# A change to a kernel

A Trainium2 kernel in raw Bass. Each change is traced through the code before it is run; then its result is given, and at the end why.

## The inputs

From the reference program:

~~~python
kernel_name = 'mk_gps_d1_gnn_r8_f77bd2'
~~~

The reference program's inputs, by name, type and shape:

~~~text
x: float32 [6250, 256]
src: int32 [106250]
dst: int32 [106250]
L0_gnn_W: float32 [8, 256, 32]
L0_gnn_bW: float32 [8, 32]
L0_gnn_a_src: float32 [8, 32]
L0_gnn_a_dst: float32 [8, 32]
L0_gnn_a_bias: float32 [8]
L0_mix_wq: float32 [256, 256]
L0_mix_wk: float32 [256, 256]
L0_mix_wv: float32 [256, 256]
L0_mix_wo: float32 [256, 256]
L0_mix_bo: float32 [256]
L0_mix_ln_k_g: float32 [64]
L0_mix_ln_k_b: float32 [64]
L0_mix_ln_v_g: float32 [64]
L0_mix_ln_v_b: float32 [64]
L0_ffn_Wg: float32 [256, 8]
L0_ffn_bg: float32 [8]
L0_ffn_W1: float32 [8, 256, 1024]
L0_ffn_b1: float32 [8, 1024]
L0_ffn_W2: float32 [8, 1024, 256]
L0_ffn_b2: float32 [8, 256]
~~~

## The kernel

This version passes the check below. Parts that the changes do not touch are left out, as marked.

~~~python
from contextlib import ExitStack
import concourse.bass as bass
from concourse import mybir
F32 = mybir.dt.float32
BF16 = mybir.dt.bfloat16
I32 = mybir.dt.int32
ALU = mybir.AluOpType
ACT = mybir.ActivationFunctionType
AX = mybir.AxisListType
MAXOP = bass.bass_isa.ReduceOp.max
P = 128
N = 6250
D = 256
KD = D // P
NT = 50
NP = NT * P
NPAIR = NT // 2
H, DH = 8, 32
ROW = D + H
WCOL = D + 2 * H
MH, MD = 4, 64
E_REAL = 2 * 50000 + N
EC = 832
EP = EC * P
HC = 32
NHIST = EC // (2 * HC)
WIN = 24
SG = 2
NG = WIN // SG
WSTEP, WLEN = 16, 40
NWROW = (EP - WLEN) // WSTEP + 1
WT = 10
NBUCK = 64
BT = 512 // NBUCK
NE, HID = 8, 1024
XROW = D + NE + 1
NOWHERE = 1 << 20
SPLIT = 9
FC = HID // P
TT = 256
XT = 58
TAIL = N - (N // P) * P
TAIL_T = N // P
EPS = 1e-5
ALPHA = 0.2
LOW, LOWER = -1e29, -1e30
assert NPAIR * 2 == NT and E_REAL <= EP and EC == NHIST * 2 * HC and TAIL_T == NT - 2
class Chain:
    def __init__(self, eng, sem):
        self.eng, self.sem, self.base, self.n = eng, sem, 0, 0
    def step(self, ins):
        self.n += 1
        ins.then_inc(self.sem, 1)
    def wait(self, upto=None):
        self.eng.wait_ge(self.sem, self.base + (self.n if upto is None else upto))
    def link(self, ins):
        self.step(ins)
        self.wait()
    def at(self, base):
        self.base, self.n = base, 0
def gps_layer(nc, x, src, dst, dst_next, gW, gbW, gas, gad, gab, wkvT, wq, woT, bo, lng, lnb, lncol,
              Wg, bg, W1, b1, W2, b2, out):
    ctx = ExitStack()
    def sb(name, shape, dt=F32):
        return ctx.enter_context(nc.sbuf_tensor(name, shape, dt))
    def sem(name):
        return ctx.enter_context(nc.semaphore(name))
    def dram(name, shape, dt=F32):
        return nc.dram_tensor(name, shape, dt, kind="Internal").ap()
    with ctx:
# ... lines 71 to 74 left out
        s2_tab = dram("s2_tab", (NP, H))
# ... lines 76 to 82 left out
        gath = sb("gath", [P, 2, WIN, ROW])
# ... lines 84 to 102 left out
        bg_b = sb("bg_b", [P, NE])
        ordn = sb("ordn", [P, NT, 4], I32)
        deg = sb("deg", [P, NT])
        rowp = sb("rowp", [P, NT])
        small = sb("small", [P, 4, NT])
        ranki = sb("ranki", [P, NT], I32)
        mxrem = sb("mxrem", [P, NT])
        winr = sb("winr", [P, NT], I32)
# ... lines 111 to 115 left out
        gmask = sb("gmask", [P, NT])
        gcumf = sb("gcumf", [P, 2, NPAIR])
        gbase = sb("gbase", [P, 2, NPAIR], I32)
        slots = sb("slots", [P, NT], I32)
        scumf = sb("scumf", [P, 2, NPAIR])
        scum = sb("scum", [P, 2, NPAIR], I32)
        nextra = sb("nextra", [P, 1], I32)
        vare = sb("vare", [P, 2])
        idx = sb("idx", [P, NT + 2, WIN], I32)
        idx_x = sb("idx_x", [P, NT + 2, WIN], I32)
        idxs = sb("idxs", [P, 2, WIN], I32)
        basei = sb("basei", [P, 2], I32)
        s2st = sb("s2st", [P, 2, H])
        rankst = sb("rankst", [P, 2], I32)
        fallf = sb("fallf", [P, 2])
        falls = sb("falls", [P, 1], I32)
        meta = sb("meta", [P, 2, NE + 1])
        metao = sb("metao", [P, 2, NE + 1])
        m_all = sb("m_all", [P, NT, H])
        den_all = sb("den_all", [P, NT, H])
        s2_all = sb("s2_all", [P, NT, H])
        stats = sb("stats", [P, 2, 6])
        mv = sb("mv", [P, 2, 2])
        rs = sb("rs", [P, 2, 2])
        kvr = sb("kvr", [P, 2, 2, 8])
        ez = sb("ez", [P, WIN, H])
# ... lines 142 to 151 left out
        def carve(area, spans):
            at, parts = spans["start"], []
            for n in spans["sizes"]:
                parts.append(area[:, at:at + n])
                at += n
            assert at <= area.shape[1], at
            return parts
# ... lines 159 to 173 left out
        xn, xTs, whs, kvs, kvq = carve(g, dict(start=4000, sizes=[2 * D, 2 * D, 2 * WCOL, 4 * D, 4 * D]))
        xn = xn.rearrange("p (b d) -> p b d", b=2)
        xTs = xTs.rearrange("p (k n) -> p k n", k=KD)
        whs = whs.rearrange("p (b c) -> p b c", b=2)
# ... lines 178 to 205 left out
        w1s, w2s, b1s, b2s, xs_s, xTe, hT = carve(
            g, dict(start=0, sizes=[2 * KD * HID, 2 * FC * D, 2 * FC, 2 * D, 2 * XROW, 2 * KD * TT, FC * TT]))
        w1s = w1s.rearrange("p (s k f) -> p s k f", s=2, k=KD)
        w2s = w2s.rearrange("p (s c n) -> p s c n", s=2, c=FC)
        b1s = b1s.rearrange("p (s c) -> p s c", s=2)
        b2s = b2s.rearrange("p (s n) -> p s n", s=2)
        xs_s = xs_s.rearrange("p (a d) -> p a d", a=2)
        xTe = xTe.rearrange("p (b k n) -> p b k n", b=2, k=KD)
        hT = hT.rearrange("p (c n) -> p c n", c=FC)
        ysb = shared[:, 0:2 * D].rearrange("p (a d) -> p a d", a=2)
        bank = [ctx.enter_context(nc.psum_tensor(f"bank{i}", [P, 512], F32)) for i in range(8)]
        S = {}
        for name in """consts pool_step dve_step dve_end passed act_step weights_in edges_in
            order_seen order_red order_known sort_in next_in sort_step sort_free sort_key sort_ps cur_in sort_placed sort_sent sorted
            hist_oh hist_used deg_ready rowp_ps ohd_ready cnt_ps cnt_used rank_ready ord_stored ord_in win_done
            mx_ready mx_done whs_free bases_free var_ready rstd_ready xn_ready tp_ready xT_ready wh_ps wh_ready
            s2_ready s2_sent s2_free s2_in kv_ps sq_ready kvar_ready krs_ready kn_ready kv_done kvd_ready t1_ps t1_ready
            mix_ps mix_ready mw_in mxs_ready base_ps base_copied base_ready tables_ready lwin_ready lwin_in idx_step
            x_ready x_win_in x_idx_ready x_pass x_done l_ready basei_ready g_blank slots_filled
            y_step lg_done lg_copied v2_ready r2_ready xn2_ready xn2_copied tp2_ready xTr_ready lg_ps x1_sent
            m01_ready pre_ps gap_ready gexp_ready slot_ready bounds_ready xs_blank xs_done xs_in xte_ps xte_ready
            h_ps h_ready y_ps y_ready ys_done ys_free""".split():
            S[name] = sem(name)
        for pass_ in ("x", "l"):
            for name in "f_in ex_in f_ready ex_ready accf_ready acc_ps unit".split():
                S[pass_, name] = sem(f"{pass_}_{name}")
            for name in "idxs_ready gath_in prod".split():
                S[pass_, name] = [sem(f"{pass_}_{name}_a"), sem(f"{pass_}_{name}_b")]
        for name in """wh_stored base_stored baseg_in ew_in ew_used""".split():
            S[name] = [sem(name + "_a"), sem(name + "_b")]
        def apart(eng):
            eng.sem_inc(S["passed"], 1)
        block = ctx.enter_context(nc.Block())
        NLOAD = 16
        unit_bound = NPAIR * (EP // WIN)
        @block.sync
        def _(sp):
            sp.dma_start(bcol, dst.rearrange("(p j) -> p j", j=EC)).then_inc(S["edges_in"], 16)
            sp.dma_start(dnext, dst_next.rearrange("(p j) -> p j", j=EC)).then_inc(S["edges_in"], 16)
            w = lambda o, i: sp.dma_start(o, i).then_inc(S["weights_in"], 16)
            w(wcat[:, :, 0:D], gW.rearrange("(k p) c -> p k c", p=P))
            w(avec[:, 0, :], gas.partition_broadcast(P))
# ... lines 248 to 262 left out
            sp.dma_start(wo_s, woT.rearrange("(k p) c -> p k c", p=P)).then_inc(S["mw_in"], 16)
            sp.wait_ge(S["consts"], 1)
            for i in range(XT // 2):
                sp.dma_start(xs_tab[i * 2 * TT:(i + 1) * 2 * TT, :].rearrange("(a p) c -> p a c", p=P),
# ... lines 267 to 269 left out
            with sp.If(unsorted > 0):
                sp.dma_start(srcc, src.rearrange("(p j) -> p j", j=EC)).then_inc(S["sort_in"], 16)
                sp.dma_start(dstc, dst.rearrange("(p j) -> p j", j=EC)).then_inc(S["sort_in"], 16)
                sp.dma_start(next_tab[0:NP, :].rearrange("(t p) c -> p t c", p=P), ordn[:, :, :]).then_inc(S["next_in"], 16)
                sp.dma_start(next_tab[NP:NP + 1, :], winr[0:1, 0:4]).then_inc(S["next_in"], 16)
                sp.wait_ge(S["win_done"], 16)
                sp.wait_ge(S["sorted"], 1)
                sp.dma_start(win_tab, bass.AP(src_tab.tensor, 0, [[WSTEP, NWROW], [1, WLEN]])).then_inc(S["win_done"], 16)
            sp.wait_ge(S["ord_stored"], 16 * NT)
            sp.dma_start(ordn[:, :, :], ord_tab.rearrange("(t p) c -> p t c", p=P)).then_inc(S["ord_in"], 16)
            sp.sem_inc(S["whs_free"], 1)
            with sp.Fori(0, NPAIR) as i:
                sp.wait_ge(S["wh_ready"], i + 1)
                for b in range(2):
                    sp.dma_start(wh_tab[bass.ds(i * (2 * P) + b * P, P), :], whs[:, b, 0:ROW]).then_inc(S["wh_stored"][b], 16)
                for b in range(2):
                    sp.wait_ge(S["wh_stored"][b], i * 16 + 16)
                sp.sem_inc(S["whs_free"], 1)
            sp.wait_ge(S["s2_sent"], 16 * NT)
            sp.dma_start(s2_all[:, :, :], s2_tab.rearrange("(t p) h -> p t h", p=P)).then_inc(S["s2_in"], 16)
            sp.sem_inc(S["bases_free"], 1)
            with sp.Fori(0, NPAIR) as i:
                sp.wait_ge(S["base_ready"], i + 1)
                for b in range(2):
                    sp.dma_start(base_tab[bass.ds(i * (2 * P) + b * P, P), :], base_s[:, b, :]).then_inc(S["base_stored"][b], 16)
                for b in range(2):
                    sp.wait_ge(S["base_stored"][b], i * 16 + 16)
                sp.sem_inc(S["bases_free"], 1)
            sp.wait_ge(S["bounds_ready"], 1)
            sp.wait_ge(S["slots_filled"], 1)
            ntile = sp.value_load(ebnd[0:1, 1, NE - 1:NE], min_val=1, max_val=XT - 1)
            sp.dma_start(xs_s, xs_tab[0:TT, :].rearrange("(a p) c -> p a c", p=P)).then_inc(S["xs_in"], 16)
# ... lines 302 to 305 left out
        def _(pool):
            def gather(o, table, index):
                return pool.indirect_dma_start(out=o, out_offset=None, in_=table,
                                               in_offset=bass.IndirectOffsetOnAxis(ap=index, axis=0))
            def scatter(table, index, i, **more):
                return pool.indirect_dma_start(out=table, out_offset=bass.IndirectOffsetOnAxis(ap=index, axis=0),
                                               in_=i, in_offset=None, **more)
            pc = Chain(pool, S["pool_step"])
            pc.step(pool.memset(ident[:, :], 0.0))
            pc.step(pool.memset(ltf[:, :], 1.0))
# ... lines 316 to 319 left out
            pc.step(pool.memset(blank[:, XROW - 1:XROW].bitcast(I32), NOWHERE))
            pc.step(pool.iota(iota_i[:, :], pattern=[[1, P]], base=0, channel_multiplier=0))
            pc.link(pool.iota(node_i[:, :], pattern=[[P, NT]], base=0, channel_multiplier=1))
            pc.step(pool.affine_select(out=ident[:, :], in_=ident[:, :], compare_op=ALU.not_equal, fill=1.0,
                                       base=0, pattern=[[-1, P]], channel_multiplier=1))
            pc.step(pool.affine_select(out=ltf[:, :], in_=ltf[:, :], compare_op=ALU.is_gt, fill=0.0,
                                       base=0, pattern=[[1, P]], channel_multiplier=-1))
            pc.link(pool.tensor_copy(iota_f[:, :], iota_i[:, :]))
            pool.tensor_copy(ltb[:, :], ltf[:, :]).then_inc(S["consts"], 1)
            pool.wait_ge(S["order_seen"], 1)
            pool.partition_all_reduce(fallf[:, 1:2], fallf[:, 0:1], P, MAXOP).then_inc(S["order_red"], 1)
            pool.wait_ge(S["order_known"], 1)
            unsorted = pool.value_load(falls[0:1, 0:1], min_val=0, max_val=1)
            with pool.If(unsorted > 0):
                pool.wait_ge(S["next_in"], 32)
                pool.sem_inc(S["sort_free"], 1)
                with pool.Fori(0, EC) as j:
                    pool.wait_ge(S["sort_key"], j + 1)
                    apart(pool)
                    gather(cur, next_tab, key).then_inc(S["cur_in"], 16)
                    pool.wait_ge(S["sort_placed"], j + 1)
                    apart(pool)
                    scatter(next_tab, key, cur).then_inc(S["sort_sent"], 16)
                    scatter(src_tab, place, edge_src).then_inc(S["sort_sent"], 16)
                    pool.wait_ge(S["sort_sent"], j * 32 + 32)
                    pool.sem_inc(S["sort_free"], 1)
                pool.sem_inc(S["sorted"], 1)
            pool.wait_ge(S["rank_ready"], 1)
            for t in range(NT):
                scatter(ord_tab, ranki[:, t:t + 1], ordn[:, t, :]).then_inc(S["ord_stored"], 16)
            def first_phase(i):
                pool.wait_ge(S["s2_ready"], i + 1)
                apart(pool)
                for b in range(2):
                    scatter(s2_tab, rankst[:, b:b + 1], s2st[:, b, :]).then_inc(S["s2_sent"], 16)
                pool.wait_ge(S["s2_sent"], i * 32 + 32)
                pool.sem_inc(S["s2_free"], 1)
            pool.sem_inc(S["s2_free"], 1)
            with pool.Fori(0, SPLIT) as i:
                first_phase(i)
            pool.wait_ge(S["mx_ready"], 1)
            pool.partition_all_reduce(mxrem[:, :], deg[:, :], P, MAXOP).then_inc(S["mx_done"], 1)
            with pool.Fori(SPLIT, NPAIR) as i:
                first_phase(i)
            for b in range(2):
                pool.wait_ge(S["wh_stored"][b], 16 * NPAIR)
            def rows(p, i, b):
                n = pool.value_load(slots[0:1, bass.ds(i * 2 + b, 1)], min_val=1, max_val=WIN)
                for k in range(WIN):
                    with pool.If(n > k):
                        gather(gath[:, b, k, :], wh_tab, idxs[:, b, k:k + 1]).then_inc(S[p, "gath_in"][b], 16)
            pool.wait_ge(S["tables_ready"], 1)
            pool.wait_ge(S["kv_done"], NPAIR + 2)
            pool.wait_ge(S["kn_ready"], NT)
            pool.memset(g, 0.0).then_inc(S["g_blank"], 1)
            pool.wait_ge(S["g_blank"], 1)
            with pool.If(unsorted > 0):
                pool.wait_ge(S["win_done"], 32)
                apart(pool)
            pool.wait_ge(S["win_done"], 16)
            pool.wait_ge(S["lwin_ready"], 1)
            for t in range(NT):
                gather(wina[:, t, :], win_tab, winr[:, t:t + 1]).then_inc(S["lwin_in"], 16)
            nx = pool.value_load(nextra[0:1, 0:1], min_val=0, max_val=EP // WIN)
            with pool.If(nx > 0):
                with pool.Fori(0, nx) as w:
                    pool.wait_ge(S["x_ready"], w + 1)
                    apart(pool)
                    lo = pool.value_load(ctl[0:1, 0:1], min_val=0, max_val=unit_bound)
                    npr = pool.value_load(ctl[0:1, 3:4], min_val=1, max_val=NPAIR)
                    ngr = pool.value_load(ctl[0:1, 2:3], min_val=1, max_val=NT // WT)
                    for gr in range(NT // WT):
                        with pool.If(ngr > gr):
                            for t in range(gr * WT, (gr + 1) * WT):
                                gather(wina[:, t, :], win_tab, winr[:, t:t + 1]).then_inc(S["x_win_in"], 16)
                    pool.wait_ge(S["x_idx_ready"], w + 1)
                    apart(pool)
                    with pool.Fori(0, npr) as i:
                        for b in range(2):
                            pool.wait_ge(S["x", "idxs_ready"][b], i + lo + 1)
                            rows("x", i, b)
                    pool.wait_ge(S["x_done"], w + 1)
                    apart(pool)
            pool.wait_ge(S["l_ready"], 1)
            for b in range(2):
                pool.wait_ge(S["base_stored"][b], 16 * NPAIR)
            with pool.Fori(0, NPAIR) as i:
# ... lines 407 to 409 left out
                pool.wait_ge(S["basei_ready"], i + 1)
                apart(pool)
                for b in range(2):
                    gather(baseg[:, b, :], base_tab, basei[:, b:b + 1]).then_inc(S["baseg_in"][b], 16)
            def x1_out(lo, hi):
                for t in range(lo, hi):
                    scatter(out, ordn[:, t, 0:1], x_all[:, t, :], bounds_check=N - 1, oob_is_err=False).then_inc(S["x1_sent"], 16)
            pool.wait_ge(S["lg_done"], 1)
            x1_out(0, NT // 3)
# ... lines 419 to 439 left out
        def _(act):
            def root(o, i, ready):
                nc.scalar.activation(o, i, ACT.Sqrt).then_inc(ready, 1)
            act.wait_ge(S["var_ready"], 1)
            root(rs[:, :, 1], rs[:, :, 0], S["rstd_ready"])
            def evacuate(i, first=False):
                act.wait_ge(S["tp_ready"], i + 1)
                if not first:
                    act.wait_ge(S["kv_ps"], i * 2)
                pair = bank[5][:, :].rearrange("p (k n) -> p k n", k=KD)
                nc.scalar.copy(xTs, pair).then_inc(S["xT_ready"], 1)
                nc.scalar.copy(xT_all[:, :, bass.ds(i * (2 * P), 2 * P)], pair).then_inc(S["xT_ready"], 1)
            def spreads(i, more=True):
                for b in range(2):
                    act.wait_ge(S["kv_ps"], i * 2 + (b + 1))
                    nc.scalar.activation(kvq[:, b, :], bank[2 + b][:, :], ACT.Square).then_inc(S["sq_ready"], 1)
                if more:
                    act.wait_ge(S["var_ready"], i + 2)
                    root(rs[:, :, 1], rs[:, :, 0], S["rstd_ready"])
                act.wait_ge(S["kvar_ready"], i + 1)
                root(kvr[:, 1, :, :], kvr[:, 0, :, :], S["krs_ready"])
            evacuate(0, True)
# ... lines 462 to 470 left out
            def exponentials(p, u, b):
                act.wait_ge(S[p, "f_in"], u * 2 + (b + 1))
                nc.scalar.activation(es[:, 3, :], es[:, 2, :], ACT.Exp).then_inc(S[p, "f_ready"], 1)
                act.wait_ge(S[p, "ex_in"], u * 2 + (b + 1))
                nc.scalar.activation(ez[:, :, :], ez[:, :, :], ACT.Exp).then_inc(S[p, "ex_ready"], 1)
# ... lines 476 to 490 left out
            def x1_root(i):
                act.wait_ge(S["v2_ready"], i + 1)
                root(rs[:, :, 1], rs[:, :, 0], S["r2_ready"])
            def x1_out(i):
                act.wait_ge(S["xn2_ready"], i + 1)
                nc.scalar.copy(xrow_all[:, bass.ds(i * 2, 2), 0:D], xn2s).then_inc(S["xn2_copied"], 1)
                act.wait_ge(S["tp2_ready"], i + 1)
                nc.scalar.copy(xTr, bank[5][:, :].rearrange("p (k n) -> p k n", k=KD)).then_inc(S["xTr_ready"], 1)
                act.wait_ge(S["xn2_copied"], i + 1)
                act.wait_ge(S["lg_ps"], i + 1)
                nc.scalar.copy(logit[:, bass.ds(i * 2, 2), :], bank[6][:, 0:2 * NE].rearrange("p (b e) -> p b e", b=2)
                               ).then_inc(S["lg_copied"], 1)
# ... lines 503 to 513 left out
            def weights(e, s):
                ew = lambda o, i: act.dma_start(o, i).then_inc(S["ew_in"][s], 16)
                ew(w1s[:, s, :, :], W1[bass.ds(e * D, D), :].rearrange("(k p) f -> p k f", p=P))
                ew(w2s[:, s, :, :], W2[bass.ds(e * HID, HID), :].rearrange("(c p) n -> p c n", p=P))
                ew(b1s[:, s, :], b1[bass.ds(e * P, P), :])
                ew(b2s[:, s, :], b2[bass.ds(e, 1), :].to_broadcast([P, D]))
# ... lines 520 to 523 left out
            def expert(ep, s):
                lo = act.value_load(ebnd[0:1, 0, bass.ds(ep * 2 + s, 1)], min_val=0, max_val=XT - 2)
                hi = act.value_load(ebnd[0:1, 1, bass.ds(ep * 2 + s, 1)], min_val=1, max_val=XT - 1)
                act.wait_ge(S["ew_in"][s], ep * 64 + 64)
                with act.Fori(lo, hi) as i:
                    for c in range(FC):
                        act.wait_ge(S["h_ps"], i * FC + (c + 1))
                        nc.scalar.activation(hT[:, c, :], bank[c % 4][:, 0:TT], ACT.Gelu,
                                             bias=b1s[:, s, c:c + 1]).then_inc(S["h_ready"], 1)
# ... lines 533 to 540 left out
        def _(v):
# ... lines 542 to 544 left out
            def inner_sum(o, i):
                return reduce(o, i, AX.X, ALU.add)
            v.wait_ge(S["edges_in"], 32)
            ch.link(tt(dfall, bcol, dnext, ALU.is_gt))
            ch.link(reduce(fallf[:, 0:1], dfall, AX.X, ALU.max))
            v.sem_inc(S["order_seen"], 1)
            v.wait_ge(S["consts"], 1)
            ch.link(ts(acol, bcol, 7, None, ALU.arith_shift_right))
            ch.link(ts(bcol, bcol, P - 1, None, ALU.bitwise_and))
# ... lines 554 to 630 left out
            v.sem_inc(S["rank_ready"], 1)
            v.wait_ge(S["weights_in"], 16 * NLOAD)
            for s in range(2):
                tmp = kvq[:, :, s * D:(s + 1) * D]
# ... lines 635 to 647 left out
            def x_rows(i):
                return lambda b: x_all[:, bass.ds(i * 2 + b, 1), :].rearrange("p o d -> p (o d)")
            def first_phase(i, now=True, ahead=True):
                if ahead:
                    for b in range(2):
                        ch.step(nc.vector.bn_stats(stats[:, b, :], x_rows(i + 1)(b)))
                    stats_in = ch.n
                if now:
                    v.wait_ge(S["wh_ps"], i + 1)
                    v.wait_ge(S["whs_free"], i + 1)
                    for b in range(2):
                        ch.step(tt(whs[:, b, :], bank[b][:, 0:WCOL], bias1, ALU.add))
                    wh_out = ch.n
                if ahead:
                    ch.wait(stats_in)
                    apart(v)
                    for b in range(2):
                        ch.step(nc.vector.bn_aggr(mv[:, b, :], stats[:, b, :]))
                    aggregated = ch.n
                if now:
                    for b in range(2):
                        v.wait_ge(S["sq_ready"], i * 2 + (b + 1))
                        ch.step(inner_sum(kvr[:, 0, b, :], kvq[:, b, :].rearrange("p (h d) -> p h d", d=MD)))
                    summed = ch.n
                if ahead:
                    ch.wait(aggregated)
                    ch.step(ts(vare[:, :], mv[:, :, 1], EPS, None, ALU.add))
                    var_in = ch.n
                if now:
                    ch.wait(wh_out)
                    v.sem_inc(S["wh_ready"], 1)
                    v.wait_ge(S["s2_free"], i + 1)
                    ch.step(copy(s2st[:, :, :], whs[:, :, ROW:WCOL]))
                    copy(rankst[:, :], ranki[:, bass.ds(i * 2, 2)]).then_inc(S["s2_ready"], 1)
                    ch.wait(summed)
                    ch.step(ts(kvr[:, 0, :, :], kvr[:, 0, :, :], 1.0 / MD, EPS, ALU.mult, ALU.add))
                    kvar_in = ch.n
                if ahead:
                    ch.wait(var_in)
                    nc.vector.reciprocal(rs[:, :, 0], vare[:, :]).then_inc(S["var_ready"], 1)
                if now:
                    ch.wait(kvar_in)
                    nc.vector.reciprocal(kvr[:, 0, :, :], kvr[:, 0, :, :]).then_inc(S["kvar_ready"], 1)
                if ahead:
                    v.wait_ge(S["rstd_ready"], i + 2)
                    if now:
                        v.wait_ge(S["tp_ready"], i + 1)
                    for b in range(2):
                        last = ts(xn[:, b, :], x_rows(i + 1)(b), mv[:, b, 0:1], rs[:, b, 1:2], ALU.subtract, ALU.mult)
                    last.then_inc(S["xn_ready"], 1)
                if now:
                    v.wait_ge(S["krs_ready"], i + 1)
                    v.wait_ge(S["kv_done"], i + 1)
                    for b in range(2):
                        tt(kvs[:, b, :].rearrange("p (h d) -> p h d", d=MD), bank[2 + b][:, :].rearrange("p (h d) -> p h d", d=MD),
                           kvr[:, 1, b, :].unsqueeze(2).to_broadcast([P, 8, MD]), ALU.mult).then_inc(S["kn_ready"], 1)
            first_phase(-1, now=False)
            start, per = ch.base + ch.n, 11
            with v.Fori(0, SPLIT) as i:
                ch.at(i * per + start)
                first_phase(i)
                assert ch.n == per, ch.n
            ch.at(start + SPLIT * per)
            v.wait_ge(S["ord_in"], 16)
            ch.step(copy(rowp[:, :], ordn[:, :, 1]))
            ch.step(copy(deg[:, :], ordn[:, :, 2]))
            ch.step(ts(valid[:, :], ordn[:, :, 0], float(N), None, ALU.is_lt))
            ch.step(nc.vector.memset(m_all[:, :, :], LOW))
            ch.step(nc.vector.memset(den_all[:, :, :], 0.0))
            ch.step(nc.vector.memset(ctlf[:, :], 0.0))
            ch.wait()
            v.sem_inc(S["mx_ready"], 1)
            def windows(c):
                c.link(copy(starti[:, :], rowp[:, :]))
                c.step(ts(winr[:, :], starti[:, :], WSTEP.bit_length() - 1, None, ALU.arith_shift_right))
                for n in range(4):
                    c.step(ts(bits[:, n, :], starti[:, :], n, 1, ALU.arith_shift_right, ALU.bitwise_and))
                c.wait()
                c.link(ts(winr[:, :], winr[:, :], NWROW - 1, None, ALU.min))
            def shifted(c, lo, n_tiles, o):
                tiles = slice(lo, lo + n_tiles)
                cur, other, width = wina, winb, WLEN
                for n in (3, 2, 1, 0):
                    width -= 1 << n
                    to = other[:, tiles, 0:width] if n else o[:, tiles, 0:WIN]
                    take = width if n else WIN
                    c.link(copy(to, cur[:, tiles, 0:take]))
                    apart(v)
                    c.link(nc.vector.copy_predicated(to, bits[:, n, tiles].unsqueeze(2).to_broadcast([P, n_tiles, take]),
                                                     cur[:, tiles, (1 << n):(1 << n) + take]))
                    cur, other = other, cur
                apart(v)
            def slot_groups(c):
                c.link(ts(small[:, 2, :], mxrem[:, :], 1.0, float(WIN), ALU.max, ALU.min))
                c.step(copy(slots[:, :], small[:, 2, :]))
                c.link(ts(small[:, 0, :], small[:, 2, :], float(SG - 1), None, ALU.add))
                c.link(copy(groups[:, :], small[:, 0, :]))
                c.link(ts(groups[:, :], groups[:, :], SG.bit_length() - 1, None, ALU.arith_shift_right))
            def running_sums(c, of_groups, of_slots):
                by_buffer = lambda a: a.rearrange("p (i b) -> p b i", b=2)
                for b in range(2):
                    for sums, at, of in ((gcumf, 5, of_groups), (scumf, 7, of_slots)):
                        c.step(scan(sums[:, b, :], onesf[:, 0:NPAIR], by_buffer(of)[:, b, :], ctlf[:, at + b:at + b + 1], ALU.mult, ALU.add))
                c.wait()
                c.step(copy(ctlf[:, 5:7], gcumf[:, :, NPAIR - 1]))
                c.step(copy(ctlf[:, 7:9], scumf[:, :, NPAIR - 1]))
                c.step(copy(scum[:, :, :], scumf[:, :, :]))
                c.step(tt(gbase[:, :, :], gcumf[:, :, :], by_buffer(groups[:, :]), ALU.subtract))
            windows(ch)
            v.sem_inc(S["lwin_ready"], 1)
            v.wait_ge(S["mx_done"], 1)
            ch.link(reduce(ctlf[:, 3:4], mxrem[:, :], AX.X, ALU.max))
            ch.link(ts(ctlf[:, 3:4], ctlf[:, 3:4], (WIN - 1) / 2 - WIN, 1.0 / WIN, ALU.add, ALU.mult))
            ch.link(ts(ctlf[:, 3:4], ctlf[:, 3:4], 0.0, None, ALU.max))
            ch.link(copy(nextra[:, :], ctlf[:, 3:4]))
            start = ch.base + ch.n
            with v.Fori(SPLIT, NPAIR - 1) as i:
                ch.at(i * per + (start - SPLIT * per))
                first_phase(i)
            ch.at(start + (NPAIR - 1 - SPLIT) * per)
            first_phase(NPAIR - 1, ahead=False)
            v.wait_ge(S["s2_in"], 16)
            ch.wait()
            v.sem_inc(S["tables_ready"], 1)
            v.wait_ge(S["mw_in"], 32)
            v.wait_ge(S["kv_done"], NPAIR + 2)
            per_head = lambda a: a.unsqueeze(1).to_broadcast([P, MH, MD])
            kv, aside = [base_s[:, i, :].rearrange("p (h d) -> p h d", h=MH) for i in range(2)]
            ch.step(nc.vector.memset(kvd, 0.0))
            ch.step(copy(ksum[:, :], bank[7][:, 0:2]))
            ch.link(tt(kv, bank[4][:, 0:D].rearrange("p (h d) -> p h d", h=MH), per_head(lngb[:, 0, 1, :]), ALU.mult))
            for j in range(2):
                ch.step(ts(aside[:, 2 * j:2 * j + 2, :], lngb[:, 1, 1, :].unsqueeze(1).to_broadcast([P, 2, MD]), ksum[:, j:j + 1], None, ALU.mult))
            ch.wait()
# ... lines 782 to 792 left out
            ch.wait()
            v.sem_inc(S["kvd_ready"], 1)
            v.wait_ge(S["t1_ps"], 1)
            ch.link(copy(t1, bank[6][:, :].rearrange("p (k c) -> p k c", k=2)))
            v.sem_inc(S["t1_ready"], 1)
            v.wait_ge(S["mix_ps"], 1)
            ch.link(copy(mixw[:, :, :], bank[7][:, :].rearrange("p (k c) -> p k c", k=2)))
            v.sem_inc(S["mix_ready"], 1)
            start, per = ch.base + ch.n, 5
            with v.Fori(0, NPAIR) as i:
                ch.at(i * per + start)
                v.wait_ge(S["base_ps"], i + 2)
                for b in range(2):
                    ch.step(tt(t1[:, b, :], bank[b][:, 0:D], bo_b[:, :], ALU.add))
                ch.wait()
                v.sem_inc(S["base_copied"], 1)
                v.wait_ge(S["bases_free"], i + 1)
                for b in range(2):
                    ch.step(tt(base_s[:, b, :], t1[:, b, :], x_rows(i)(b), ALU.add))
                ch.wait()
                v.sem_inc(S["base_ready"], 1)
                ch.step(copy(x_all[:, bass.ds(i * 2, 2), :], zeros[:, :].unsqueeze(1).to_broadcast([P, 2, D])))
                assert ch.n == per, ch.n
            ch.at(start + NPAIR * per)
            v.wait_ge(S["lwin_in"], 16 * NT)
            shifted(ch, 0, NT, idx)
            UNIT = 14
            def stage(p, i, b, index):
                copy(idxs[:, b, :], index[:, bass.ds(i * 2 + b, 1), :].rearrange("p o k -> p (o k)")
                     ).then_inc(S[p, "idxs_ready"][b], 1)
            def attend(p, cu, i, u, b, meanwhile=None):
                cu.at(u * (2 * UNIT) + b * UNIT)
                t = i * 2 + b
                one = lambda a: a[:, bass.ds(t, 1), :].rearrange("p o h -> p (o h)")
                ngath = v.value_load(scum[0:1, b, bass.ds(i, 1)], min_val=1, max_val=NT * EP)
                v.wait_ge(S[p, "gath_in"][b], ngath * 16)
                cu.step(ts(pen[:, :], iota_f[:, 0:WIN], deg[:, bass.ds(t, 1)], LOWER, ALU.is_ge, ALU.mult))
                cu.link(tt(ez[:, :, :], gath[:, b, :, D:ROW], s2_all[:, bass.ds(t, 1), :].to_broadcast([P, WIN, H]), ALU.add))
                cu.link(nc.vector.scalar_tensor_tensor(ez[:, :, :], ez[:, :, :], ALPHA, ez[:, :, :], ALU.mult, ALU.max))
                cu.link(tt(ez[:, :, :], ez[:, :, :], pen[:, :].unsqueeze(2).to_broadcast([P, WIN, H]), ALU.add))
# ... lines 833 to 862 left out
            def next_stage(p, i, b, n, index):
                if isinstance(i, int):
                    stage(p, i + 1, b, index)
                else:
                    with v.If(i < n - 1):
                        stage(p, i + 1, b, index)
            cx, ci, cu = Chain(v, S["x_pass"]), Chain(v, S["idx_step"]), Chain(v, S["x", "unit"])
            PASS, IDX = 38, 8
# ... lines 871 to 935 left out
            def nodes(i):
                copy(basei[:, :], ordn[:, bass.ds(i * 2, 2), 0]).then_inc(S["basei_ready"], 1)
            def x1_rows(i):
                ce.at(i * per)
# ... lines 940 to 961 left out
            def x1_norm(i):
                ce.at(i * per + (per - 2))
                v.wait_ge(S["r2_ready"], i + 1)
                v.wait_ge(S["lg_copied"], i + 1)
                for b in range(2):
                    ce.step(ts(xn2s[:, b, :], x_rows(i)(b), mv[:, b, 0:1], rs[:, b, 1:2], ALU.subtract, ALU.mult))
                ce.wait()
                v.sem_inc(S["xn2_ready"], 1)
                assert ce.n == 2, ce.n
            def l_pair(i, first=False):
                def between_a():
                    x1_rows(i - 1)
                    nodes(i)
                attend("l", cl, i, i, 0, None if first else between_a)
                next_stage("l", i, 0, NPAIR, idx)
                attend("l", cl, i, i, 1, None if first else lambda: x1_norm(i - 1))
                next_stage("l", i, 1, NPAIR, idx)
# ... lines 979 to 1059 left out
            def tokens_in(i, par):
                v.wait_ge(S["xs_in"], i * 16 + 16)
                copy(meta[:, :, :], xs_s[:, :, D:XROW])
                v.wait_ge(S["xte_ps"], i + 1)
                copy(xTe[:, bass.ds(par, 1), :, :].rearrange("p o k n -> p (o k) n"),
                     bank[6][:, :].rearrange("p (k n) -> p k n", k=KD)).then_inc(S["xte_ready"], 1)
# ... lines 1066 to 1089 left out
        def _(pe):
            mm = nc.tensor.matmul
            pe.wait_ge(S["consts"], 1)
            zb = zeros[:, :].bitcast(BF16)[:, 0:NT]
            mm(bank[0][:, 0:NT], onesb[:, :], zb, start=True, stop=False)
# ... lines 1095 to 1123 left out
            pe.sem_inc(S["kv_done"], 1)
            def kv_outer(i, rows=(P, P)):
                for b in range(2):
                    if rows[b]:
                        pe.wait_ge(S["kn_ready"], i * 2 + (b + 1))
                        for j in range(2):
                            keys = kvs[0:rows[b], b, j * P:(j + 1) * P]
                            mm(bank[4][:, j * P:(j + 1) * P], keys, kvs[0:rows[b], b, D + j * P:D + (j + 1) * P], start=False, stop=False)
                            mm(bank[7][:, j:j + 1], keys, onesf[0:rows[b], 0:1], start=False, stop=False)
                        last = mm(bank[6][:, 0:D], onesf[0:rows[b], :], kvs[0:rows[b], b, D:2 * D], start=False, stop=False)
                last.then_inc(S["kv_done"], 1)
            def first_phase(i, first=False):
                pe.wait_ge(S["xn_ready"], i + 1)
                if not first:
                    pe.wait_ge(S["xT_ready"], i * 2)
                for k in range(KD):
                    for b in range(2):
                        last = nc.tensor.transpose(bank[5][:, k * 2 * P + b * P:k * 2 * P + (b + 1) * P],
                                                   xn[:, b, k * P:(k + 1) * P], ident[:, :])
                last.then_inc(S["tp_ready"], 1)
                pe.wait_ge(S["xT_ready"], i * 2 + 1)
                if not first:
                    pe.wait_ge(S["wh_ready"], i)
                for b in range(2):
                    for k in range(KD):
                        last = mm(bank[b][:, 0:WCOL], xTs[:, k, b * P:(b + 1) * P], wcat[:, k, :], start=(k == 0), stop=(k == KD - 1))
                last.then_inc(S["wh_ps"], 1)
                if not first:
                    pe.wait_ge(S["kn_ready"], i * 2)
                for b in range(2):
                    for k in range(KD):
                        last = mm(bank[2 + b][:, :], xTs[:, k, b * P:(b + 1) * P], wkv[:, k, :], start=(k == 0), stop=(k == KD - 1))
                    last.then_inc(S["kv_ps"], 1)
            first_phase(0, True)
            with pe.Fori(1, NPAIR) as i:
# ... lines 1159 to 1161 left out
            for at in (bank[4][:, 0:D], bank[7][:, 0:2], bank[6][:, 0:D]):
                last = mm(at, ident[:, :], zeros[:, 0:at.shape[1]], start=False, stop=True)
            last.then_inc(S["kv_done"], 1)
            pe.wait_ge(S["mw_in"], 32)
            pe.wait_ge(S["kvd_ready"], 1)
            for j in range(2):
                last = mm(bank[6][:, j * D:(j + 1) * D], kvd[:, j, :], wq_s[:, j, :], start=True, stop=True)
            last.then_inc(S["t1_ps"], 1)
            pe.wait_ge(S["t1_ready"], 1)
            for k in range(KD):
                for j in range(2):
# ... lines 1173 to 1176 left out
            def mixed(i, first=False):
                pe.wait_ge(S["mxs_ready"], i + 1)
                if not first:
                    pe.wait_ge(S["base_copied"], i)
                for b in range(2):
                    for k in range(KD):
                        last = mm(bank[b][:, 0:D], mxs[:, k, b * P:(b + 1) * P], mixw[:, k, :], start=(k == 0), stop=(k == KD - 1))
                last.then_inc(S["base_ps"], 1)
# ... lines 1185 to 1187 left out
            def slot_sums(p, i, u, b):
                ng = pe.value_load(groups[0:1, bass.ds(i * 2 + b, 1)], min_val=1, max_val=NG)
                nprod = pe.value_load(gbase[0:1, b, bass.ds(i, 1)], min_val=0, max_val=NT * EP)
                pe.wait_ge(S[p, "accf_ready"], u * 2 + (b + 1))
                mm(bank[b][:, 0:D], ident[:, :], accf[:, :], start=True, stop=False)
                for q in range(NG):
                    with pe.If(ng > q):
                        pe.wait_ge(S[p, "prod"][b], nprod + (q + 1))
                        for k in range(q * SG, (q + 1) * SG):
                            mm(bank[b][:, 0:D], ident[:, :], gath[:, b, k, 0:D], start=False, stop=False)
                mm(bank[b][:, 0:D], ident[:, :], zeros[:, :], start=False, stop=True).then_inc(S[p, "acc_ps"], 1)
# ... lines 1199 to 1212 left out
            def gate(i):
                pe.wait_ge(S["xn2_ready"], i + 1)
                for k in range(KD):
                    for b in range(2):
                        last = nc.tensor.transpose(bank[5][:, k * 2 * P + b * P:k * 2 * P + (b + 1) * P],
                                                   xn2s[:, b, k * P:(k + 1) * P], ident[:, :])
                last.then_inc(S["tp2_ready"], 1)
                pe.wait_ge(S["xTr_ready"], i + 1)
                for b in range(2):
                    for k in range(KD):
                        last = mm(bank[6][:, b * NE:(b + 1) * NE], xTr[:, k, b * P:(b + 1) * P], wg_s[:, k, :], start=(k == 0), stop=(k == KD - 1))
                last.then_inc(S["lg_ps"], 1)
# ... lines 1225 to 1234 left out
            def tokens_in(i, first=False):
                pe.wait_ge(S["xs_in"], i * 16 + 16)
                if not first:
                    pe.wait_ge(S["xte_ready"], i)
                for k in range(KD):
                    for a in range(2):
                        last = nc.tensor.transpose(bank[6][:, k * TT + a * P:k * TT + (a + 1) * P],
                                                   xs_s[:, a, k * P:(k + 1) * P], ident[:, :])
                last.then_inc(S["xte_ps"], 1)
# ... lines 1244 to 1251 left out
                    def up(i, c):
                        pe.wait_ge(S["h_ready"], i * FC + (c + 1))
                        for k in range(KD):
                            last = mm(bank[c % 4][:, 0:TT], w1s[:, s, k, c * P:(c + 1) * P],
                                      xTe[:, bass.ds(i % 2, 1), k, :].rearrange("p o n -> p (o n)"), start=(k == 0), stop=(k == KD - 1))
                        last.then_inc(S["h_ps"], 1)
                    def down(i, c):
                        pe.wait_ge(S["h_ready"], i * FC + (c + 5))
                        for a in range(2):
                            last = mm(bank[4 + a][:, 0:D], hT[:, c, a * P:(a + 1) * P], w2s[:, s, c, :], start=(c == 0), stop=(c == FC - 1))
                        if c == FC - 1:
                            last.then_inc(S["y_ps"], 1)
# ... lines 1264 to 1275 left out
def kernel(x, src, dst, L0_gnn_W, L0_gnn_bW, L0_gnn_a_src, L0_gnn_a_dst, L0_gnn_a_bias, L0_mix_wq, L0_mix_wk, L0_mix_wv,
# ... lines 1277 to 1283 left out
    arrays = {
# ... lines 1285 to 1299 left out
        "lncol": a(np.tile(np.stack([np.asarray(L0_mix_ln_k_g), np.asarray(L0_mix_ln_k_b)], axis=1), (P // MD, 1))),
# ... lines 1301 to 1308 left out
    args = [nc.dram_tensor(f"in_{n}", v.shape, mybir.dt.from_np(v.dtype), kind="ExternalInput").ap() for n, v in arrays.items()]
    out = nc.dram_tensor("out", (N, D), F32, kind="ExternalOutput").ap()
# ... lines 1311 to 1314 left out
~~~

## The check

Each version is built for the chip and then run in the instruction-level simulator with its race detector on. The run must end, and the outputs must be finite and agree with the reference within bounds. A version can fail by a data race, a semaphore race, a deadlock, NaN or inf, wrong values, a read of memory that it has not written, or a refusal by the build. The simulator fills memory that was never written with NaN and refuses most reads of bytes that still belong to an earlier tile.

## Change 1, to the kernel above

~~~diff
--- before.py
+++ after.py
@@ -125,8 +125,6 @@
         idx_x = sb("idx_x", [P, NT + 2, WIN], I32)
         idxs = sb("idxs", [P, 2, WIN], I32)
         basei = sb("basei", [P, 2], I32)
-        s2st = sb("s2st", [P, 2, H])
-        rankst = sb("rankst", [P, 2], I32)
         fallf = sb("fallf", [P, 2])
         falls = sb("falls", [P, 1], I32)
         meta = sb("meta", [P, 2, NE + 1])
@@ -215,11 +213,11 @@
         ysb = shared[:, 0:2 * D].rearrange("p (a d) -> p a d", a=2)
         bank = [ctx.enter_context(nc.psum_tensor(f"bank{i}", [P, 512], F32)) for i in range(8)]
         S = {}
-        for name in """consts pool_step dve_step dve_end passed act_step weights_in edges_in
+        for name in """consts pool_step dve_step dve_end passed weights_in edges_in
             order_seen order_red order_known sort_in next_in sort_step sort_free sort_key sort_ps cur_in sort_placed sort_sent sorted
             hist_oh hist_used deg_ready rowp_ps ohd_ready cnt_ps cnt_used rank_ready ord_stored ord_in win_done
             mx_ready mx_done whs_free bases_free var_ready rstd_ready xn_ready tp_ready xT_ready wh_ps wh_ready
-            s2_ready s2_sent s2_free s2_in kv_ps sq_ready kvar_ready krs_ready kn_ready kv_done kvd_ready t1_ps t1_ready
+            s2_in kv_ps sq_ready kvar_ready krs_ready kn_ready kv_done kvd_ready t1_ps t1_ready
             mix_ps mix_ready mw_in mxs_ready base_ps base_copied base_ready tables_ready lwin_ready lwin_in idx_step
             x_ready x_win_in x_idx_ready x_pass x_done l_ready basei_ready g_blank slots_filled
             y_step lg_done lg_copied v2_ready r2_ready xn2_ready xn2_copied tp2_ready xTr_ready lg_ps x1_sent
@@ -282,11 +280,10 @@
                 sp.wait_ge(S["wh_ready"], i + 1)
                 for b in range(2):
                     sp.dma_start(wh_tab[bass.ds(i * (2 * P) + b * P, P), :], whs[:, b, 0:ROW]).then_inc(S["wh_stored"][b], 16)
-                for b in range(2):
-                    sp.wait_ge(S["wh_stored"][b], i * 16 + 16)
+                    sp.dma_start(s2_tab[bass.ds(i * (2 * P) + b * P, P), :], whs[:, b, ROW:WCOL]).then_inc(S["wh_stored"][b], 16)
+                for b in range(2):
+                    sp.wait_ge(S["wh_stored"][b], i * 32 + 32)
                 sp.sem_inc(S["whs_free"], 1)
-            sp.wait_ge(S["s2_sent"], 16 * NT)
-            sp.dma_start(s2_all[:, :, :], s2_tab.rearrange("(t p) h -> p t h", p=P)).then_inc(S["s2_in"], 16)
             sp.sem_inc(S["bases_free"], 1)
             with sp.Fori(0, NPAIR) as i:
                 sp.wait_ge(S["base_ready"], i + 1)
@@ -347,22 +344,8 @@
             pool.wait_ge(S["rank_ready"], 1)
             for t in range(NT):
                 scatter(ord_tab, ranki[:, t:t + 1], ordn[:, t, :]).then_inc(S["ord_stored"], 16)
-            def first_phase(i):
-                pool.wait_ge(S["s2_ready"], i + 1)
-                apart(pool)
-                for b in range(2):
-                    scatter(s2_tab, rankst[:, b:b + 1], s2st[:, b, :]).then_inc(S["s2_sent"], 16)
-                pool.wait_ge(S["s2_sent"], i * 32 + 32)
-                pool.sem_inc(S["s2_free"], 1)
-            pool.sem_inc(S["s2_free"], 1)
-            with pool.Fori(0, SPLIT) as i:
-                first_phase(i)
             pool.wait_ge(S["mx_ready"], 1)
             pool.partition_all_reduce(mxrem[:, :], deg[:, :], P, MAXOP).then_inc(S["mx_done"], 1)
-            with pool.Fori(SPLIT, NPAIR) as i:
-                first_phase(i)
-            for b in range(2):
-                pool.wait_ge(S["wh_stored"][b], 16 * NPAIR)
             def rows(p, i, b):
                 n = pool.value_load(slots[0:1, bass.ds(i * 2 + b, 1)], min_val=1, max_val=WIN)
                 for k in range(WIN):
@@ -371,6 +354,8 @@
             pool.wait_ge(S["tables_ready"], 1)
             pool.wait_ge(S["kv_done"], NPAIR + 2)
             pool.wait_ge(S["kn_ready"], NT)
+            for b in range(2):
+                pool.wait_ge(S["wh_stored"][b], 32 * NPAIR)
             pool.memset(g, 0.0).then_inc(S["g_blank"], 1)
             pool.wait_ge(S["g_blank"], 1)
             with pool.If(unsorted > 0):
@@ -380,6 +365,8 @@
             pool.wait_ge(S["lwin_ready"], 1)
             for t in range(NT):
                 gather(wina[:, t, :], win_tab, winr[:, t:t + 1]).then_inc(S["lwin_in"], 16)
+            for t in range(NT):
+                gather(s2_all[:, t, :], s2_tab, ordn[:, t, 0:1]).then_inc(S["s2_in"], 16)
             nx = pool.value_load(nextra[0:1, 0:1], min_val=0, max_val=EP // WIN)
             with pool.If(nx > 0):
                 with pool.Fori(0, nx) as w:
@@ -676,9 +663,6 @@
                 if now:
                     ch.wait(wh_out)
                     v.sem_inc(S["wh_ready"], 1)
-                    v.wait_ge(S["s2_free"], i + 1)
-                    ch.step(copy(s2st[:, :, :], whs[:, :, ROW:WCOL]))
-                    copy(rankst[:, :], ranki[:, bass.ds(i * 2, 2)]).then_inc(S["s2_ready"], 1)
                     ch.wait(summed)
                     ch.step(ts(kvr[:, 0, :, :], kvr[:, 0, :, :], 1.0 / MD, EPS, ALU.mult, ALU.add))
                     kvar_in = ch.n
@@ -702,7 +686,7 @@
                         tt(kvs[:, b, :].rearrange("p (h d) -> p h d", d=MD), bank[2 + b][:, :].rearrange("p (h d) -> p h d", d=MD),
                            kvr[:, 1, b, :].unsqueeze(2).to_broadcast([P, 8, MD]), ALU.mult).then_inc(S["kn_ready"], 1)
             first_phase(-1, now=False)
-            start, per = ch.base + ch.n, 11
+            start, per = ch.base + ch.n, 10
             with v.Fori(0, SPLIT) as i:
                 ch.at(i * per + start)
                 first_phase(i)
@@ -766,7 +750,6 @@
                 first_phase(i)
             ch.at(start + (NPAIR - 1 - SPLIT) * per)
             first_phase(NPAIR - 1, ahead=False)
-            v.wait_ge(S["s2_in"], 16)
             ch.wait()
             v.sem_inc(S["tables_ready"], 1)
             v.wait_ge(S["mw_in"], 32)
@@ -815,6 +798,7 @@
                 assert ch.n == per, ch.n
             ch.at(start + NPAIR * per)
             v.wait_ge(S["lwin_in"], 16 * NT)
+            v.wait_ge(S["s2_in"], 16 * NT)
             shifted(ch, 0, NT, idx)
             UNIT = 14
             def stage(p, i, b, index):
~~~

### Trace

1. The hunks, in order.
- Declarations: SBUF tensors `s2st` and `rankst` go.
- Semaphore list: `act_step`, `s2_ready`, `s2_sent` and `s2_free` go; `s2_in` stays.
- SP loop: each `b` gains a DMA `whs[:, b, ROW:WCOL]` to `s2_tab`, on `wh_stored[b]`; the wait becomes `i * 32 + 32`; the `s2_sent` wait and the bulk load of `s2_all` go.
- Pool: the per-pair scatters go, and the `wh_stored` waits move below `kn_ready` with bound `32 * NPAIR`.
- Pool: 50 gathers `s2_all[:, t, :]` from `s2_tab` by `ordn[:, t, 0:1]`, on `s2_in`.
- Vector `first_phase`: the `s2_free` wait and two copies go; `per` becomes 10.
- Vector: the `s2_in` wait of 16 goes before `tables_ready`; a wait of `16 * NT` comes after `lwin_in`.

2. Are all uses of the removed names gone? The printed uses of `s2st`, `rankst`, `s2_ready`, `s2_sent` and `s2_free` lie in removed lines. `act_step` has no printed use; the activation engine's helpers increment named semaphores such as `rstd_ready` and `krs_ready`. Parts of that engine are left out, so a hidden use stays an unseen line. No printed line raises a KeyError.

3. Does the step count match the assert? With `now` and `ahead` both true: two `bn_stats`, two `tt` into `whs`, two `bn_aggr`, two `inner_sum`, one `vare`, one `kvr` scale. That is 10; the old 11 included the `s2st` copy. The `rankst` copy incremented `s2_ready`, not the chain. Loop i=0 has base `start`, i=8 has `start + 80`, and after the loop `start + 90`. The second loop starts at `9*10 + (start - 90) = start`, and ends at `start + 15*10`. The last call, `ahead=False`, adds 2+2+1=5 steps and `ch.wait()` covers them. The bases agree with the increments made.

4. Does the new mapping give the same values? Before, node `i*256 + b*128 + p` scattered its row to `s2_tab[rank]`, and `s2_all[p, t]` took row `t*128 + p`, so it held the node of that rank. Now `s2_tab` row n holds node n, and `s2_all[p, t]` takes row `ordn[p, t, 0]`. `ordn` was reloaded from `ord_tab`, to which `scatter(ord_tab, ranki[:, t:t + 1], ordn[:, t, :])` sent the node rows by rank. Column 0 is the node: `x1_out` scatters `out` by `ordn[:, t, 0:1]`, and `valid` tests it against N. The same row reaches the same place.

5. Could a padding node's index leave the table? The wh loop writes rows for i=0 (0..255), i=12 (3072..3327) and i=24 (6144..6399), so all 6400 rows exist. Column 0 also goes to `basei`, and `gather(baseg[:, b, :], base_tab, basei[:, b:b + 1])` has no bounds check; `base_tab` is stored for the same 6400 rows. `node_i` spans 0..6399. The indices stay inside, and each row is written before it is read, if step 7 holds.

6. Does the SP wait cover both transfers? Each `wh_stored[b]` receives two DMAs of 16 per trip. At i=0 the wait is 32, at i=12 it is 416, at i=24 it is 800. Each is the sum of everything issued so far, so no later DMA can fill it; the Trainium skill's DMA page says only the full count shows that the data landed. The next trip's DMAs are issued after these waits. `whs_free` follows them, and vector's `first_phase` writes `whs` only after `v.wait_ge(S["whs_free"], i + 1)`, so the new read of columns 264..271 is protected. Those columns are written by `tt(whs[:, b, :], ...)` over all 272, with `ch.wait(wh_out)` before `wh_ready`. The DMA sees finished bytes.

7. Are the pool gathers ordered after the table stores? Pool waits for `32 * NPAIR` = 800 on both semaphores, the final totals, then memsets `g`, then gathers. The moved wait still stands before `pool.memset(g, 0.0)`, which matters because `whs` is carved from `g`. `wh_tab` gathers come later too. Index bytes: SP writes `ordn` on `ord_in`, vector waits 16 on it before incrementing `mx_ready`, and pool waits `mx_ready`. Closed by that chain.

8. Vector lost its `s2_in` wait, which also implied that SP's last `whs` reads were complete. Can vector now write `whs` memory while the last DMAs read it? After `tables_ready` it writes `kvd`, `ksum`, `base_s`, then `t1`, `mixw` and the bases. The carving of some of these is left out. If any lay in `g`, the pool memset of all `g`, released by `tables_ready`, `kv_done` and `kn_ready`, would race with vector in the passing code, since nothing there waits for the matrices of the mix. `whs` is in `g` by its printed carve. So these vector writes lie elsewhere on the printed evidence, and the pool memset itself has its `wh_stored` wait.

9. Did the removed pool waits carry another order? The all-reduce of `deg` into `mxrem` still waits `mx_ready`, which comes after the vector chain wait. `ordn` overwrite still waits `ord_stored` at 800. `winr`, gathered after `lwin_ready`, is unchanged. The removed `s2_free` handshake only guarded the two deleted buffers.

10. Is `s2_all` ready for every reader? The printed reader is `attend`, in `cu.link(tt(ez..., s2_all...))`. Both x and l attention come after `shifted(ch, 0, NT, idx)`, which follows `v.wait_ge(S["s2_in"], 16 * NT)`. The 50 gathers of 16 give exactly 800, with no other increment, so different completion orders cannot meet it early. Part of `attend` is left out.

11. Can anything wait in a circle? Vector reaches `tables_ready` with `whs_free` supplied by SP alone, and in its wh loop SP needs only `wh_ready` and its own stores. Pool then passes, issues window gathers and s2 gathers without needing vector's base loop. Vector's base loop needs `bases_free`, given after the SP wh loop, and the matmuls. If `nx > 0`, pool waits `x_ready` only after issuing the s2 gathers. No cycle appears.

12. Operands: an SBUF slice of 8 floats to a DRAM row of 8 is a plain copy from SP. The gather on pool writes SBUF from DRAM with an int32 column of `ordn`, the same operand form `x1_out` uses. No PSUM or cast is involved, and SBUF use shrinks.

13. Forecast: the rank scatter is replaced by a rank gather of the same permutation, counts are consistent, and lifetimes hold. The riskiest new access is the gather of `s2_tab` into `s2_all`, closed on the write side by the pool wait for `32 * NPAIR` and on the read side by the vector wait for `16 * NT`. The remaining doubt is the unseen carving of step 8 and unseen uses of `act_step`. A pass is expected.

Verdict before the run: it passes the check (chance of passing: 88 in 100).

### Result

The version passed the check.

## Why change 1 passed

A near version failed with a data race:

~~~text
RaceCondition: Single-core race (core 0)
WRITE(gath) without proper synchronization with prior op READ(gath) that updates wh_stored_a to 784, but this WRITE only waited on wh_stored_a >= 768. The prior op is SDMA packets on HWDGE queue of SP (qSPDynamicHW) engines 0,1,2,3,4,5,6,7,8,9,10,11,12,13,14,15 (#147 on engine 0).
Prior Instruction I-141 :  SP DMACopy out=[dt.float32@wh_tab_set:R[SP_tmp_139][[264, 128], [1, 264]], R64[SP_bcreg1_lo:SP_bcreg1_hi]] in=[dt.float32@gath_set+5024:[[12672, 128], [1, 264]], R64[SP_bcreg1_lo:SP_bcreg1_hi]] queue=qSPDynamicHW mode=Copy oob_is_err=True cce_op=AluOpType.bypass single_packet=False ant_dge_precooked=True  update:S[wh_stored_a]+=16
[cut]
~~~

From that version to this one:

~~~diff
--- before.py
+++ after.py
@@ -355,4 +355,6 @@
             pool.wait_ge(S["kv_done"], NPAIR + 2)
             pool.wait_ge(S["kn_ready"], NT)
+            for b in range(2):
+                pool.wait_ge(S["wh_stored"][b], 32 * NPAIR)
             pool.memset(g, 0.0).then_inc(S["g_blank"], 1)
             pool.wait_ge(S["g_blank"], 1)
@@ -364,6 +366,4 @@
             for t in range(NT):
                 gather(wina[:, t, :], win_tab, winr[:, t:t + 1]).then_inc(S["lwin_in"], 16)
-            for b in range(2):
-                pool.wait_ge(S["wh_stored"][b], 32 * NPAIR)
             for t in range(NT):
                 gather(s2_all[:, t, :], s2_tab, ordn[:, t, 0:1]).then_inc(S["s2_in"], 16)
~~~

The weakest place is `pool.memset(g, 0.0)`. It blanks memory that holds `whs`: xn and xTs take 512 columns each from 4000, so `whs` starts at 5024, the offset in the message's `gath_set+5024`. SP's last trip still reads it. In the passing version `pool.wait_ge(S["wh_stored"][b], 32 * NPAIR)`, 800 on each semaphore, stands before the memset.

The near version had that wait only after the window gathers. Its waits on `tables_ready`, `kv_done` and `kn_ready` do not include SP's last stores. Vector's last `whs_free` wait, for 25, proves SP's wait of trip 23: 24 * 32 = 768. The last trip's `wh_tab` DMA raises the semaphore to 784 and the `s2_tab` DMA to 800. These are the message's 768 and 784. The message's printed part does not name the writer; the memset is the likely one.

The old kernel waited `16 * NPAIR` before the memset, and vector's `s2_in` wait lay behind SP's whole loop too. The rule comes from the code and the message: an overwrite by another engine must wait for the DMA that reads the bytes. The skill's DMA page adds that only the full count shows a DMA is done.

The trace in hindsight. Step 7 decided it: it saw that `whs` is carved from `g` and that the moved wait, 800 on both semaphores, precedes the memset. Step 6 supplied the counts 32, 416 and 800, which recount correctly, as do the ten chain steps of step 3. 

Step 13 ranks the `s2_tab` gather as riskiest, while the near version failed at an overwrite of `gath`, likely the memset.

Step 8 infers the place of `kvd`, `t1` and the others from left-out carves, and steps 2, 4 and 10 lean on left-out lines as well. The pass settles these doubts for the simulator run only; a run on a chip is not run.

To carry over. When a store loop gains DMAs and its completion wait is moved, check that the wait for the new full count still precedes the first overwrite of the source buffer, through every alias, and not just the first read of the table.
